# A change to a kernel

A Trainium2 kernel in raw Bass. Each change is traced through the code before it is run; then its result is given, and at the end why.

## The inputs

The reference program's inputs, by name, type and shape:

~~~text
L0_attn_x: float32 [8, 512, 256]
L0_attn_w_qkv: float32 [256, 768]
L0_attn_w_out: float32 [256, 256]
L0_attn_decay_param: float32 [16]
L0_ffn_router_w: float32 [32, 256]
L0_ffn_router_b: float32 [32]
L0_ffn_gate_w: float32 [32, 192, 256]
L0_ffn_up_w: float32 [32, 192, 256]
L0_ffn_down_w: float32 [32, 256, 192]
L0_ffn_shared_gate_w: float32 [192, 256]
L0_ffn_shared_up_w: float32 [192, 256]
L0_ffn_shared_down_w: float32 [256, 192]
~~~

## The kernel

This version passes the check below. Parts that the changes do not touch are left out, as marked.

~~~python
import concourse.bass as bass
from concourse import mybir
from contextlib import ExitStack
def moe_block(nc, x, w_qkv, w_out, decay_param, router_w, router_b, gate_w, up_w, down_w,
              shared_gate_w, shared_up_w, shared_down_w, w_late, out):
    f32, f16, i32, u32 = mybir.dt.float32, mybir.dt.float16, mybir.dt.int32, mybir.dt.uint32
    ALU = mybir.AluOpType
    ACT = mybir.ActivationFunctionType
    AX = mybir.AxisListType
    P = 128
    NB, S, H = x.shape
    T = NB * S
    NT = T // P
    TS = S // P
    HC = H // P
    HEADS = decay_param.shape[0]
    D = H // HEADS
    E, I, _ = gate_w.shape
    K = 4
    LN_EPS = 1e-5
    DEN_EPS = 1e-6
    IC = I - P
    GU = 2 * I
    GUW = HC * 2 * GU
    DNW = 4 * H
    EW = GUW + DNW
    NE = E + 1
    PREP = 3
    EARLY = PREP * NB
    ROUTED = T * K // P + E - 1
    TILES = NT + ROUTED
    ROUND = 4
    DEEP = 16
    XG = 7
    BATCH = 8
    LISTED = (ROUTED + BATCH - 1) // BATCH * BATCH
    CAP = T + P
    ROW = 2 * H + 32
    ID_AT, SHARE_AT, EXP_AT = 2 * H, 2 * H + 8, 2 * H + 16
    SCALE = 1.8
    xv = x.rearrange("b (j p) h -> b p j h", p=P)
    ctx = ExitStack()
    with ctx:
        def sb(name, shape, dt):
            return ctx.enter_context(nc.sbuf_tensor(name, shape, dt))
        def ps(name, shape, dt=f32):
            return ctx.enter_context(nc.psum_tensor(name, shape, dt))
        def sem(name):
            return ctx.enter_context(nc.semaphore(name))
        ACCS = 3
        xrow = nc.dram_tensor("xrow_scratch", [T, ROW // 2], f32, kind="Internal").ap()
        xlist = nc.dram_tensor("xlist_scratch", [E * CAP, ROW // 2], f32, kind="Internal").ap()
        acc = [nc.dram_tensor(f"acc{n}_scratch", [T + P, H], f32, kind="Internal").ap() for n in range(ACCS)]
# ... lines 54 to 57 left out
        pad_block = nc.dram_tensor("pad_scratch", [P, ROW // 2], f32, kind="Internal").ap()
# ... lines 59 to 61 left out
        W = sb("W", [P, NE * EW], f16)
        LATE = (NE - EARLY) * EW // 2
        late = W[:, EARLY * EW:NE * EW].bitcast(f32)
        ARENA = 8448
        arena = sb("arena", [P, ARENA], f32)[:, :]
        def carver(region, size):
            at = [0]
            def carve(words):
                a = at[0]
                at[0] += words
                assert at[0] <= size, (at[0], size)
                return region[:, a:at[0]]
            return carve
# ... lines 75 to 79 left out
        kphi = [carve(S) for _ in range(HC)]
        qks = [carve(S) for _ in range(HC)]
        qphi = [carve(S) for _ in range(HC)]
        ksum = [carve(S) for _ in range(HC)]
        kvsum = [carve(S) for _ in range(HC)]
        attn_words = carve(HC * S)
# ... lines 86 to 102 left out
        STAGES = 2
        PART_AT = [0, GU, 2 * GU, 2 * GU + 2 * H]
        PARTS = len(PART_AT) - 1
# ... lines 106 to 114 left out
        STAGED = PREP * (3 * H + HC * (I + IC))
# ... lines 116 to 139 left out
        before = sb("before", [P, P], f16)
# ... lines 141 to 153 left out
        LISTS = 4
# ... lines 155 to 167 left out
        head_sums = blockones.rearrange("p (h d) -> p h d", d=D)[:, :, 0]
        headsel = x1_sb[0:HEADS, 1, :]
        ones_row = x1_sb[0:1, 2, 0:P]
        rw_nat = x1_sb[0:E, 0, :]
        rb_row = x1_sb[0:1, 3, 0:E]
        psT = [ps(f"psT{n}", [P, 512]) for n in range(3)]
        psK = ps("psK", [P, S])
        psQ = ps("psQ", [P, S])
        psV = ps("psV", [P, S])
        psD = ps("psD", [P, 2, S])
        psX = [psT[0][:, 0:H].bitcast(f16), psT[1][:, 0:H].bitcast(f16)]
        psG = [psK, psQ]
        psN = [psK, psQ]
        psA = [bank[:, 0:3 * P // 2].bitcast(f16) for bank in (psV, psT[2])]
        psY = [psD[:, 0, 0:H], psD[:, 1, 0:H]]
        consts_loaded = sem("consts_loaded")
        wattn_loaded = sem("wattn_loaded")
        x_loaded = [sem(f"x_loaded{n}") for n in range(2)]
        residual_loaded = sem("residual_loaded")
        wstage_loaded = sem("wstage_loaded")
        x1_stored = sem("x1_stored")
        xrow_stored = sem("xrow_stored")
        setup_pool = sem("setup_pool")
        consts_made = sem("consts_made")
        setup_mm = sem("setup_mm")
        setup_act = sem("setup_act")
        setup_dve = sem("setup_dve")
        ln_stats = [sem(f"ln_stats{n}") for n in range(2)]
        ln_aggr = [sem(f"ln_aggr{n}") for n in range(2)]
        ln_vare = [sem(f"ln_vare{n}") for n in range(2)]
        ln_rstd = [sem(f"ln_rstd{n}") for n in range(2)]
        ln_less, ln_shift = sem("ln_less"), sem("ln_shift")
        xn_ready = sem("xn_ready")
        xn_transposed = sem("xn_transposed")
        xnT_ready = sem("xnT_ready")
        k_ready, q_ready, v_ready = sem("k_ready"), sem("q_ready"), sem("v_ready")
        k_acted, q_acted = sem("k_acted"), sem("q_acted")
        kphi_done, kv_done, ksum_done = sem("kphi_done"), sem("kv_done"), sem("ksum_done")
        qphi_done, kvsum_done = sem("qphi_done"), sem("kvsum_done")
        qks_done, qkv_done = sem("qks_done"), sem("qkv_done")
        den_ready = sem("den_ready")
        den_clipped, den_inverted = sem("den_clipped"), sem("den_inverted")
        rden_spread, rden_turned = sem("rden_spread"), sem("rden_turned")
        attn_done = sem("attn_done")
        proj_ready = sem("proj_ready")
        x1_done = sem("x1_done")
        xn2_ready = sem("xn2_ready")
        hi_done = sem("hi_done")
        split_done = sem("split_done")
        xn2_transposed = sem("xn2_transposed")
        xT2_ready = sem("xT2_ready")
        logits_ready = sem("logits_ready")
        logits_done = sem("logits_done")
        top_done = sem("top_done")
        topi_done = sem("topi_done")
        prep_transposed = sem("prep_transposed")
        prep_hi = sem("prep_hi")
        prep_lo = sem("prep_lo")
        ids_made, route_made = sem("ids_made"), sem("route_made")
        share_shifted, share_exp, share_done = sem("share_shifted"), sem("share_exp"), sem("share_done")
        exps_done, picks_made, taken_done, seen_done = sem("exps_done"), sem("picks_made"), sem("taken_done"), sem("seen_done")
        rank_ready, picks_ranked, rank_done, dest_done = sem("rank_ready"), sem("picks_ranked"), sem("rank_done"), sem("dest_done")
        pay_stored = sem("pay_stored")
        list_loaded = [sem(f"list_loaded{n}") for n in range(LISTS)]
        rows_listed = [sem(f"rows_listed{n}") for n in range(LISTS)]
        dump_stored, zeros_made, zeros_stored = sem("dump_stored"), sem("zeros_made"), sem("zeros_stored")
        chain = sem("chain")
        counts_ready, counts_kept, pads_made, pad_stored, pads_listed = sem("counts_ready"), sem("counts_kept"), sem("pads_made"), sem("pad_stored"), sem("pads_listed")
        owner_done, owner_turned, tables_done = sem("owner_done"), sem("owner_turned"), sem("tables_done")
        late_loaded = [[sem(f"late_loaded{n}_{p}") for p in range(PARTS)] for n in range(STAGES)]
        late_hi, late_lo = sem("late_hi"), sem("late_lo")
        xg_loaded = [sem(f"xg_loaded{c}") for c in range(XG)]
        y_kept = [sem(f"y_kept{c}") for c in range(ROUND)]
        y_stored = [sem(f"y_stored{c}") for c in range(ROUND)]
        x_turned, xT_done, share_picked, token_copied = sem("x_turned"), sem("xT_done"), sem("share_picked"), sem("token_copied")
        gu_ready, silu_done, a_done = sem("gu_ready"), sem("silu_done"), sem("a_done")
        a_hi_done, a_split = sem("a_hi_done"), sem("a_split")
        a_turned, aT_done = sem("a_turned"), sem("aT_done")
        y_ready, y_done = sem("y_ready"), sem("y_done")
# ... lines 247 to 249 left out
        def shared_tile(t):
            return 0 <= t < NT
        def routed_tile(t):
            return NT <= t < TILES
        def a_tile(t):
            return 0 <= t < TILES
        def listed(j):
            return rows_listed[j % LISTS], 16 * K * (j // LISTS + 1)
        LIST_FROM = [0, 0, 0] + [4 + 13 * n for n in range(NB - 2)] + [89]
        FETCHED = [(LIST_FROM[b] + 7) // K for b in range(NB + 2)]
        PADDED = [E * max(b - 1, 0) // (NB - 2) for b in range(NB + 1)]
        def y_sent(t):
            if shared_tile(t):
                return y_kept[t % ROUND], 16 * (t // ROUND + 1)
            return y_stored[t % ROUND], 16 * ((t - NT) // ROUND + 1)
        class Step:
            def __init__(self, b):
                self.b = b
                self.past, self.before, self.now, self.after = 2 <= b, 1 <= b <= NB, b < NB, b < NB - 1
        def steps(do):
            for b in range(NB + 1):
                do(Step(b))
        def wait_apart(eng, semaphore, value):
            eng.wait_ge(semaphore, value)
            nc.vector.memset(carrier[:, :], 0.0)
        SLOTS = [("prep", n) for n in range(6)] \
            + [("xn2", j) for j in range(TS)] + [("prep", n) for n in range(6, 9)]
        assert len(SLOTS) == 13
        ORDER = [("rank", 0)] + SLOTS
        def bank_at(kind, n):
            return 2 if kind == "rank" else SLOTS.index((kind, n)) % 3
        def bank_of(kind, n):
            return psT[bank_at(kind, n)]
        def evacuated(kind, n, b):
            if kind == "rank":
                return picks_ranked, b - 1
            if kind == "prep":
                return prep_lo, 9 * b + n + 1
            return xT2_ready, TS * (b - 1) + n + 1
        def there(kind, st):
            return {"rank": st.past, "prep": st.now, "xn2": st.before}[kind]
        def wait_bank(eng, kind, n, st):
            at = ORDER.index((kind, n))
            for b in range(st.b, -1, -1):
                for other in reversed(ORDER[:at] if b == st.b else ORDER):
                    if there(other[0], Step(b)) and bank_at(*other) == bank_at(kind, n):
                        eng.wait_ge(*evacuated(*other, b))
                        return
# ... lines 298 to 315 left out
        def staged(b):
            return 16 * (4 + 2 * PREP) * (b + 1) + 16 * 4
        LATE_N = NE - EARLY
        IN_LAST_PASS = STAGES * PARTS
        def late_part(t):
            k = t - 2 - (t - 2) // 4
            return divmod(IN_LAST_PASS + k, PARTS) if 2 <= t and t % 4 != 1 and IN_LAST_PASS + k < PARTS * LATE_N else None
        WS = 256.0
        @block.sync
        def _(sp):
            row_at = [[sp.alloc_register(f"row_at{half}_{n}") for n in range(BATCH)] for half in range(2)]
            row_of = [0] * TILES
            def rows_of(batch):
                sp.load(row_at[batch % 2], row_i[0:1, BATCH * batch:BATCH * (batch + 1)])
                for n, r in enumerate(row_at[batch % 2][0:ROUTED - BATCH * batch]):
                    row_of[NT + BATCH * batch + n] = sp.snap(r, min_val=0, max_val=E * CAP - P)
            def load_late(n, p):
                if n >= STAGES:
                    sp.wait_ge(late_lo, PARTS * (n - STAGES) + p + 1)
                sp.dma_start(stage[n % STAGES][p], w_late[n][:, PART_AT[p]:PART_AT[p + 1]]).then_inc(late_loaded[n % STAGES][p], 16)
# ... lines 336 to 359 left out
            def store_payload(b):
                sp.wait_ge(ids_made, b + 1)
                sp.wait_ge(share_done, b + 1)
                sp.dma_start(xrow_v[b][:, :, H:ROW // 2], payload).then_inc(pay_stored, 16)
            FIRST = XG
            def load_list(j):
                if j >= LISTS:
                    sp.wait_ge(*listed(j - LISTS))
                if j == 0:
                    sp.wait_ge(pad_stored, 16)
                sp.wait_ge(xrow_stored, 16 * (j // TS + 1))
                sp.wait_ge(pay_stored, 16 * (j // TS + 1))
                sp.dma_start(list_row[j % LISTS][:, :], xrow_tiles[j]).then_inc(list_loaded[j % LISTS], 16)
            def step(st):
                b = st.b
                if b >= 3:
                    for j in range(FETCHED[b], FETCHED[b] + 2):
                        load_list(j)
                if b == NB:
                    sp.wait_ge(prep_transposed, 9 * NB)
                    for n in range(STAGES):
                        for p in range(PARTS):
                            load_late(n, p)
                    sp.wait_ge(xn_ready, TS * NB)
                    for t in range(FIRST):
                        load_tile(t)
                if st.past:
                    store_payload(b - 2)
                if st.before:
                    sp.wait_ge(x1_done, 2 * b)
                    sp.dma_start(x1_v[b - 1], x1_sb).then_inc(x1_stored, 16)
                    sp.wait_ge(split_done, 2 * b)
                    sp.dma_start(xrow_v[b - 1][:, :, 0:H], row_words).then_inc(xrow_stored, 16)
                if st.now:
                    if not st.before:
                        sp.wait_ge(setup_mm, 1)
                    sp.dma_start(x1_sb, xv[b]).then_inc(residual_loaded, 16)
                if b == 1:
                    sp.wait_ge(pads_made, 1)
                    sp.dma_start(pad_block, pad_row).then_inc(pad_stored, 16)
                    sp.wait_ge(pad_stored, 16)
                if 1 <= b < NB - 1:
                    for e in range(PADDED[b], PADDED[b + 1]):
                        sp.dma_start(xlist_e[e, 0:P], pad_block).then_inc(pads_listed, 16)
                if b >= 2:
                    for j in range(FETCHED[b] + 2 if b >= 3 else 0, FETCHED[b + 1]):
                        load_list(j)
                if st.after:
                    sp.wait_ge(prep_transposed, 9 * b + 9)
                    load_experts(sp, b + 1)
                if b == 0:
                    for n in range(2):
                        sp.dma_start(acc[n][T:T + P], x[0, 0:P]).then_inc(dump_stored, 16)
            steps(step)
            AHEAD = XG - 1
# ... lines 415 to 434 left out
                    sp.dma_start(sums[b][n], acc_v[n][b]).then_inc(sums_loaded[b], 16)
            for b in range(NB):
                sp.wait_ge(sums_added, b + 1)
                sp.dma_start(out_v[b], sums[b][0]).then_inc(out_stored, 16)
            sp.wait_ge(out_stored, 16 * NB)
        def w_halves(e, part):
            off = 2 * part * GU if part < HC else GUW
            width = GU if part < HC else 2 * H
            return W[:, e * EW + off:e * EW + off + width], W[:, e * EW + off + width:e * EW + off + 2 * width], width
        @block.gpsimd
        def _(pool):
            nc.gpsimd.memset(ident32[:, :], 0.0).then_inc(setup_pool, 1)
            nc.gpsimd.memset(row_words, 0.0).then_inc(zeros_made, 1)
            nc.gpsimd.memset(headsel, 0.0).then_inc(setup_pool, 1)
            nc.gpsimd.memset(ones_row, 1.0).then_inc(consts_made, 1)
            nc.gpsimd.memset(mhalf[:, :], -0.5).then_inc(consts_made, 1)
            pool.wait_ge(setup_pool, 2)
            nc.gpsimd.affine_select(out=ident32[:, :], in_=ident32[:, :], compare_op=ALU.not_equal, fill=1.0,
                                    base=0, pattern=[[-1, P]], channel_multiplier=1).then_inc(consts_made, 1)
            hv = headsel.rearrange("p (h d) -> p h d", d=D)
            nc.gpsimd.affine_select(out=hv, in_=hv, compare_op=ALU.not_equal, fill=1.0,
                                    base=0, pattern=[[-1, HEADS], [0, D]], channel_multiplier=1).then_inc(consts_made, 1)
            pool.wait_ge(consts_made, 4)
            nc.gpsimd.tensor_copy(ident16[:, :], ident32[:, :]).then_inc(consts_made, 1)
            nc.gpsimd.iota(iota_i, [[1, E]], base=0, channel_multiplier=0).then_inc(setup_pool, 1)
            nc.gpsimd.iota(tiles_i[:, 0:2], [[P, 2]], base=0, channel_multiplier=1).then_inc(setup_pool, 1)
            nc.gpsimd.memset(before[:, :], 1.0).then_inc(setup_pool, 1)
            nc.gpsimd.memset(payload, 0.0).then_inc(route_made, 1)
            nc.gpsimd.memset(one16[:, :], 1.0).then_inc(route_made, 1)
            nc.gpsimd.memset(one[:, :], 1.0).then_inc(route_made, 1)
            nc.gpsimd.memset(seen[0][:, :, :], 1 / TS).then_inc(route_made, 1)
            pool.wait_ge(setup_pool, 5)
            nc.gpsimd.tensor_copy(iota_e[:, :], iota_i).then_inc(route_made, 1)
            nc.gpsimd.tensor_copy(row[:, :], tiles_i[:, 0:2]).then_inc(route_made, 1)
            nc.gpsimd.affine_select(out=before[:, :], in_=before[:, :], compare_op=ALU.is_ge, fill=0.0,
                                    base=-1, pattern=[[1, P]], channel_multiplier=-1).then_inc(route_made, 1)
            nc.gpsimd.memset(pad_row, 0.0).then_inc(setup_pool, 1)
            pool.wait_ge(setup_pool, 6)
            nc.gpsimd.iota(pad_row[:, ID_AT // 2:ID_AT // 2 + 1].bitcast(i32), [[0, 1]], base=T, channel_multiplier=1).then_inc(pads_made, 1)
            def k_sum_product(b, c):
                pool.wait_ge(qphi_done, HC * b + c + 1)
                pool.wait_ge(ksum_done, HC * b + c + 1)
                nc.gpsimd.tensor_tensor(qks[c], qphi[c], ksum[c], ALU.mult).then_inc(qks_done, 1)
            def kv_sum_product(b, c):
                pool.wait_ge(kvsum_done, HC * b + c + 1)
                nc.gpsimd.tensor_tensor(kvsum[c], qphi[c], kvsum[c], ALU.mult).then_inc(qkv_done, 1)
            def root(n, b):
                pool.wait_ge(ln_vare[n], b + 1)
                if n == 0 and b >= 1:
                    pool.wait_ge(xn_ready, TS * b)
                nc.gpsimd.tensor_tensor(rstd[n][:, :], vare[n][:, :], mhalf[:, :], ALU.pow).then_inc(ln_rstd[n], 1)
                if n == 0:
                    pool.wait_ge(ln_less, b + 1)
                    pool.wait_ge(ln_rstd[0], b + 1)
                    nc.gpsimd.tensor_tensor(shift, less, rstd[0][:, :], ALU.mult).then_inc(ln_shift, 1)
            def list_rows(a, z):
                for n in range(a, z):
                    j = n // K
                    if n % K == 0:
                        pool.wait_ge(list_loaded[j % LISTS], 16 * (j // LISTS + 1))
                        pool.wait_ge(dest_done, j // TS + 1)
                    nc.gpsimd.indirect_dma_start(xlist[:, :], bass.IndirectOffsetOnAxis(ap=dest[:, n:n + 1], axis=0),
                                                 list_row[j % LISTS][:, :], None).then_inc(rows_listed[j % LISTS], 16)
            def number_rows(b):
                if b >= 1:
                    pool.wait_ge(pay_stored, 16 * b)
                nc.gpsimd.iota(ids, [[P, TS], [0, 1]], base=P * TS * b, channel_multiplier=1).then_inc(ids_made, 1)
            def step(st):
                b = st.b
                def list_some(a, z):
                    if b >= 2:
                        list_rows(min(LIST_FROM[b] + a, LIST_FROM[b + 1]), min(LIST_FROM[b] + z, LIST_FROM[b + 1]))
                if st.past:
                    number_rows(b - 2)
                if b >= 3:
                    list_some(0, 3)
                if st.after:
                    root(0, b + 1)
                if b >= 3:
                    list_some(3, 6)
                if st.now:
                    k_sum_product(b, 0)
                if b >= 3:
                    list_some(6, 8)
                if st.before:
                    root(1, b - 1)
                if b >= 3:
                    list_some(8, 9)
                if st.before:
                    for h in range(2):
                        part = slice(2 * h, 2 * h + 2)
                        pool.wait_ge(hi_done, 2 * (b - 1) + h + 1)
                        nc.gpsimd.tensor_tensor(rows[:, part, H:2 * H], xn2[:, part], rows[:, part, 0:H], ALU.subtract).then_inc(split_done, 1)
                if st.now:
                    kv_sum_product(b, 0)
                if b >= 3:
                    list_some(9, 10)
                if st.now:
                    k_sum_product(b, 1)
                if b >= 3:
                    list_some(10, 12)
                if st.now:
                    kv_sum_product(b, 1)
                list_some(12 if b >= 3 else 0, 20)
            root(0, 0)
            steps(step)
            number_rows(NB - 1)
            list_rows(LIST_FROM[NB + 1], K * NT)
            pool.wait_ge(x1_stored, 16 * NB)
            pool.wait_ge(dump_stored, 16 * 2)
            pool.wait_ge(zeros_stored, 16 * (NB + 1))
            for t in range(NT - ROUND, NT):
                pool.wait_ge(*y_sent(t))
            for t in range(NT, TILES):
                pool.wait_ge(token_copied, t - NT + 1)
                pool.wait_ge(y_done, t + 1)
                if t - ACCS >= NT:
                    pool.wait_ge(*y_sent(t - ACCS))
                nc.gpsimd.indirect_dma_start(acc[t % ACCS][:, :], bass.IndirectOffsetOnAxis(ap=token[:, (t - NT) % DEEP:(t - NT) % DEEP + 1], axis=0),
                                             y_sb[t % ROUND], None, compute_op=ALU.add).then_inc(y_stored[t % ROUND], 16)
        @block.scalar
        def _(act):
            act.dma_start(decay_in[:, :], decay_param.rearrange("(h o) -> h o", o=1)).then_inc(consts_loaded, 16)
            act.dma_start(rb_row, router_b.rearrange("(o e) -> o e", o=1)).then_inc(consts_loaded, 16)
            act.dma_start(rw_nat, router_w).then_inc(consts_loaded, 16)
            act.dma_start(wout_sb, w_out.rearrange("(c p) n -> p c n", p=P)).then_inc(wattn_loaded, 16)
            act.wait_ge(setup_mm, 1)
            nc.scalar.activation(decay[:, :], psT[0][:, 0:HC], ACT.Exp, scale=-1.0).then_inc(setup_act, 1)
            nc.scalar.activation(blockones, psT[1][:, 0:P], ACT.Copy).then_inc(setup_act, 1)
            nc.scalar.activation(rb[:, :], psV[:, 0:E], ACT.Copy).then_inc(setup_act, 1)
            nc.scalar.activation(rwT[:, :, 0, :], psD[:, 0, 0:HC * E].rearrange("p (c e) -> p c e", c=HC), ACT.Copy).then_inc(setup_act, 1)
            def act_tile(t):
                if t == 0:
                    share_out(NB - 1)
                if a_tile(t):
                    act.wait_ge(gu_ready, t + 1)
                    if t >= 1:
                        act.wait_ge(a_done, t)
                    nc.scalar.activation(gate, psG[t % 2][:, 0:I], ACT.Silu, scale=1 / WS).then_inc(silu_done, 1)
                if a_tile(t - 1):
# ... lines 575 to 587 left out
                        act.wait_ge(share_picked, t - 2 - NT + 1)
                        nc.scalar.activation(y_sb[(t - 2) % ROUND], psY[t % 2], ACT.Copy, scale=share[:, (t - 2 - NT) % DEEP:(t - 2 - NT) % DEEP + 1]).then_inc(y_done, 1)
                    else:
                        nc.scalar.activation(y_sb[(t - 2) % ROUND], psY[t % 2], ACT.Copy, scale=1 / WS).then_inc(y_done, 1)
                if late_part(t):
                    if t == 2:
                        act.wait_ge(proj_ready, 2 * NB)
                        act.wait_ge(attn_done, HC * NB)
                    late_high(*late_part(t))
            def late_high(n, p):
                act.wait_ge(late_loaded[n % STAGES][p], 16 * (n // STAGES + 1))
                hi, _, _ = w_halves(EARLY + n, p)
                nc.scalar.activation(hi, stage[n % STAGES][p], ACT.Copy, scale=WS).then_inc(late_hi, 1)
            def share_out(b):
                act.wait_ge(share_shifted, b + 1)
                nc.scalar.activation(shares, shares, ACT.Exp).then_inc(share_exp, 1)
            def norm_in(b):
                act.wait_ge(ln_shift, b + 1)
                if b >= 1:
                    act.wait_ge(xn_transposed, HC * b)
                for j in range(TS):
                    nc.scalar.activation(xn[:, j], x_sb[b % 2][:, j], ACT.Identity, bias=shift[:, j:j + 1], scale=rstd[0][:, j:j + 1]).then_inc(xn_ready, 1)
            def xn_out(b):
                for c in range(HC):
                    act.wait_ge(xn_transposed, HC * b + c + 1)
                    nc.scalar.activation(xnT[:, c, :], psN[c][:, :], ACT.Copy).then_inc(xnT_ready, 1)
            def rows_hi(b, h):
                act.wait_ge(xn2_ready, TS * b + 2 * h + 2)
                nc.scalar.activation(rows[:, 2 * h:2 * h + 2, 0:H], xn2[:, 2 * h:2 * h + 2], ACT.Copy).then_inc(hi_done, 1)
            def prep_out(b, n):
                act.wait_ge(prep_transposed, 9 * b + n + 1)
                dst, _, width = w_halves(PREP * b + n // 3, n % 3)
                nc.scalar.activation(dst, bank_of("prep", n)[:, 0:width], ACT.Copy, scale=WS).then_inc(prep_hi, 1)
            def k_parts(b, c):
                act.wait_ge(k_ready, HC * b + c + 1)
                nc.scalar.activation(kv[c], psK[:, :], ACT.Exp)
                nc.scalar.activation(kphi[c], psK[:, :], ACT.Relu).then_inc(k_acted, 1)
            def q_parts(b, c):
                act.wait_ge(q_ready, HC * b + c + 1)
                nc.scalar.activation(qks[c], psQ[:, :], ACT.Exp)
                nc.scalar.activation(qphi[c], psQ[:, :], ACT.Relu).then_inc(q_acted, 1)
            def step(st):
                b = st.b
                if st.now:
                    k_parts(b, 0)
                if st.before:
                    act.wait_ge(den_inverted, b)
                    nc.scalar.activation(attn_words.rearrange("p (n d) -> p n d", d=D), rden[:, :].unsqueeze(2).to_broadcast([P, TS * HEADS, D]), ACT.Copy).then_inc(rden_spread, 1)
                if st.now:
                    q_parts(b, 0)
                if st.past:
                    share_out(b - 2)
                if b == NB:
                    for n in range(STAGES):
                        for p in range(PARTS):
                            late_high(n, p)
                if st.after:
                    norm_in(b + 1)
                if b + 2 < NB:
                    act.wait_ge(xn_ready, TS * (b + 1))
                    act.dma_start(x_sb[b % 2], xv[b + 2]).then_inc(x_loaded[b % 2], 16)
                if st.now:
                    k_parts(b, 1)
                    prep_out(b, 0)
                    q_parts(b, 1)
                    prep_out(b, 1)
                if st.before:
                    if b == 1:
                        act.wait_ge(zeros_stored, 16 * (NB + 1))
                    else:
                        act.wait_ge(xrow_stored, 16 * (b - 1))
                    rows_hi(b - 1, 0)
                if st.now:
                    prep_out(b, 2)
                if st.before:
                    rows_hi(b - 1, 1)
                if st.after:
                    xn_out(b + 1)
                if st.now:
                    prep_out(b, 3)
                    prep_out(b, 4)
                    prep_out(b, 5)
                if st.before:
                    for j in range(TS):
                        act.wait_ge(xn2_transposed, TS * (b - 1) + j + 1)
                        nc.scalar.activation(xT2[j % 2].rearrange("p s c t -> p (s c t)"),
                                             bank_of("xn2", j)[:, 0:H].bitcast(f16), ACT.Copy).then_inc(xT2_ready, 1)
                if st.now:
                    for n in range(6, 9):
                        prep_out(b, n)
# ... lines 678 to 683 left out
        def _(dve):
            def norm_stats(n, src, b):
                for j in range(TS):
                    nc.vector.bn_stats(stats[n][:, j], src[:, j]).then_inc(ln_stats[n], 1)
                wait_apart(dve, ln_stats[n], TS * b + TS)
                for j in range(TS):
                    nc.vector.bn_aggr(mv[n][:, j], stats[n][:, j]).then_inc(ln_aggr[n], 1)
                if n == 0 and b >= 1:
                    dve.wait_ge(ln_shift, b)
                wait_apart(dve, ln_aggr[n], TS * b + TS)
                nc.vector.tensor_scalar(vare[n][:, :], mv[n][:, :, 1], LN_EPS, None, ALU.add).then_inc(ln_vare[n], 1)
                if n == 0:
                    nc.vector.tensor_scalar(less, mv[0][:, :, 0], -1.0, None, ALU.mult).then_inc(ln_less, 1)
            dve.wait_ge(x_loaded[0], 16)
            norm_stats(0, x_sb[0], 0)
# ... lines 699 to 706 left out
            def norm(n, dst, src, b, done):
                dve.wait_ge(ln_rstd[n], b + 1)
                for j in range(TS):
                    nc.vector.tensor_scalar(dst[:, j], src[:, j], mv[n][:, j, 0:1], rstd[n][:, j:j + 1],
                                            ALU.subtract, ALU.mult).then_inc(done, 1)
            def phi(b, c):
                n = HC * b + c
                dve.wait_ge(k_acted, n + 1)
                nc.vector.scalar_tensor_tensor(kphi[c], kv[c], 1.0, kphi[c], ALU.min, ALU.add).then_inc(kphi_done, 1)
                dve.wait_ge(q_acted, n + 1)
                nc.vector.scalar_tensor_tensor(qphi[c], qks[c], 1.0, qphi[c], ALU.min, ALU.add).then_inc(qphi_done, 1)
            def k_sum(b, c):
                n = HC * b + c
                dve.wait_ge(kphi_done, n + 1)
                nc.vector.tensor_tensor_scan(ksum[c], decay[:, c:c + 1].to_broadcast([P, S]), kphi[c], 0.0, ALU.mult, ALU.add).then_inc(ksum_done, 1)
            def k_times_v(b, c):
                dve.wait_ge(v_ready, HC * b + c + 1)
                if not (isinstance(b, int) and b == 0):
                    dve.wait_ge(attn_done, HC * b)
                nc.vector.tensor_tensor(kv[c], psV[:, :], kphi[c], ALU.mult).then_inc(kv_done, 1)
            def kv_sum(b, c):
                dve.wait_ge(kv_done, HC * b + c + 1)
                nc.vector.tensor_tensor_scan(kvsum[c], decay[:, c:c + 1].to_broadcast([P, S]), kv[c], 0.0, ALU.mult, ALU.add).then_inc(kvsum_done, 1)
            def prep_out(b, n):
                dve.wait_ge(prep_hi, 9 * b + n + 1)
                hi, dst, width = w_halves(PREP * b + n // 3, n % 3)
                nc.vector.scalar_tensor_tensor(dst, bank_of("prep", n)[:, 0:width], WS, hi, ALU.mult, ALU.subtract).then_inc(prep_lo, 1)
            def step(st):
                b = st.b
# ... lines 736 to 745 left out
                if st.before:
                    for c in range(HC):
                        if c == 0:
                            dve.wait_ge(rden_turned, b)
                            dve.wait_ge(qkv_done, HC * b)
                        nc.vector.tensor_tensor(attnT[:, c, :], kvsum[c], psD[:, c, :], ALU.mult).then_inc(attn_done, 1)
                if st.past:
                    count_rows(b - 2)
                if st.now:
                    phi(b, 0)
                    k_sum(b, 0)
                    k_times_v(b, 0)
                if st.before:
                    for h in range(2):
                        if h == 0:
                            dve.wait_ge(residual_loaded, 16 * b)
                        dve.wait_ge(proj_ready, 2 * (b - 1) + h + 1)
                        nc.vector.tensor_tensor(x1_sb[:, 2 * h:2 * h + 2], psD[:, h, :].rearrange("p (j h) -> p j h", h=H),
                                                x1_sb[:, 2 * h:2 * h + 2], ALU.add).then_inc(x1_done, 1)
                    dve.wait_ge(x1_done, 2 * b)
                    norm_stats(1, x1_sb, b - 1)
                if st.past:
                    rank_picks(b - 2)
                    place(b - 2)
                if st.now:
                    for n in range(2):
                        prep_out(b, n)
                if b == NB:
                    for m in range(2):
                        late_low(*divmod(m, PARTS))
                if st.before:
                    dve.wait_ge(x1_stored, 16 * b)
                    norm(1, xn2, x1_sb, b - 1, xn2_ready)
                if st.now:
                    kv_sum(b, 0)
                    prep_out(b, 2)
                    phi(b, 1)
                    for n in range(3, 6):
                        prep_out(b, n)
                    k_sum(b, 1)
                    k_times_v(b, 1)
                    kv_sum(b, 1)
                if b == NB:
                    dve.wait_ge(split_done, 2 * NB)
                    for m in range(2, STAGES * PARTS):
                        late_low(*divmod(m, PARTS))
                if st.before:
                    dve.wait_ge(logits_ready, TS * b)
                    nc.vector.tensor_tensor(logits[:, :, :], psD[:, 0, 0:TS * E].rearrange("p (j e) -> p j e", e=E),
                                            rb[:, :].unsqueeze(1).to_broadcast([P, TS, E]), ALU.add).then_inc(logits_done, 1)
                if st.now:
                    for n in range(6, 9):
                        prep_out(b, n)
                if st.before:
                    wait_apart(dve, logits_done, b + 1)
                    for j in range(TS):
                        nc.vector.max(top8[:, j], logits[:, j]).then_inc(top_done, 1)
                    wait_apart(dve, top_done, TS * b)
                    for j in range(TS):
                        nc.vector.max_index(idx8[:, j], top8[:, j], logits[:, j]).then_inc(topi_done, 1)
            links = [0]
            def link(instruction):
                links[0] += 1
                instruction.then_inc(chain, 1)
                dve.wait_ge(chain, links[0])
            def choose(b):
                v = nc.vector
                if b >= 1:
                    dve.wait_ge(pay_stored, 16 * b)
                v.tensor_tensor(shares, top8[:, :, 0:K], top8[:, :, 0:1].to_broadcast([P, TS, K]), ALU.subtract).then_inc(share_shifted, 1)
                dve.wait_ge(topi_done, TS * (b + 1))
                v.tensor_copy(row_experts, idx8[:, :, 0:K]).then_inc(exps_done, 1)
            def count_rows(b):
                v = nc.vector
                dve.wait_ge(exps_done, b + 1)
                v.tensor_tensor(picks_v, iota_e[:, :].unsqueeze(1).unsqueeze(1).to_broadcast([P, TS, K, E]),
                                row_experts.unsqueeze(3).to_broadcast([P, TS, K, E]), ALU.is_equal).then_inc(picks_made, 1)
                dve.wait_ge(picks_made, b + 1)
                link(v.tensor_tensor(paired, picks_v[:, :, 0:2], picks_v[:, :, 2:K], ALU.add))
                v.tensor_tensor(taken[:, :, :], paired[:, :, 0], paired[:, :, 1], ALU.add).then_inc(taken_done, 1)
                dve.wait_ge(taken_done, b + 1)
                v.tensor_tensor(seen[(b + 1) % 2][:, :, :], seen[b % 2][:, :, :], taken[:, :, :], ALU.add).then_inc(seen_done, 1)
# ... lines 828 to 830 left out
            def rank_picks(b):
                v = nc.vector
                dve.wait_ge(rank_ready, b + 1)
                v.tensor_tensor(ranked_v, picks_v, bank_of("rank", 0)[:, 0:TS * E].rearrange("p (j e) -> p j e", j=TS).unsqueeze(2).to_broadcast([P, TS, K, E]),
                                ALU.mult).then_inc(picks_ranked, 1)
                dve.wait_ge(picks_ranked, b + 1)
                v.tensor_reduce(rank[:, :], ranked.rearrange("p (n e) -> p n e", e=E), AX.X, ALU.add).then_inc(rank_done, 1)
            def place(b):
                v = nc.vector
                dve.wait_ge(rank_done, b + 1)
                v.scalar_tensor_tensor(dest[:, TS * K * b:TS * K * (b + 1)].rearrange("p (j k) -> p j k", k=K), row_experts, float(CAP), rank[:, :].rearrange("p (j k) -> p j k", k=K),
                                       ALU.mult, ALU.add).then_inc(dest_done, 1)
                dve.wait_ge(share_exp, b + 1)
                link(v.tensor_reduce(share_sum[:, :], shares, AX.X, ALU.add))
                link(v.reciprocal(share_sum[:, :], share_sum[:, :]))
                v.scalar_tensor_tensor(shares, shares, SCALE / WS, share_sum[:, :].unsqueeze(2).to_broadcast([P, TS, K]),
                                       ALU.mult, ALU.mult).then_inc(share_done, 1)
            def count_tiles():
                v = nc.vector
                dve.wait_ge(counts_ready, 1)
                v.tensor_copy(counts[:, :], psD[:, 0, 0:E]).then_inc(counts_kept, 1)
                dve.wait_ge(counts_kept, 1)
                link(v.tensor_scalar(tiles_i[:, :], counts[:, :], -1.0, None, ALU.add))
                link(v.tensor_scalar(tiles_i[:, :], tiles_i[:, :], P.bit_length() - 1, None, ALU.arith_shift_right))
            def end_tiles():
                v = nc.vector
                v.scalar_tensor_tensor(at_end[:, :], iota_e[:, :], float(CAP), counts[:, :], ALU.mult, ALU.add)
                link(v.tensor_copy(tiles[:, :], tiles_i[:, :]))
                link(v.tensor_tensor_scan(tile_end[:, :], one[:, :].to_broadcast([P, E]), tiles[:, :], 0.0, ALU.mult, ALU.add))
                link(v.scalar_tensor_tensor(at_end[:, :], tile_end[:, :], -float(P), at_end[:, :], ALU.mult, ALU.add))
                link(v.tensor_tensor(step_up[:, 0:E - 1], at_end[:, 1:E], at_end[:, 0:E - 1], ALU.subtract))
            def own_tiles(n):
                v = nc.vector
                link(v.tensor_scalar(ended[n][:, :], tile_end[:, :], row[:, n:n + 1], None, ALU.is_le, ALU.add, accum_out=owner[:, n:n + 1]))
                link(v.tensor_tensor(ended[n][:, 0:E - 1], ended[n][:, 0:E - 1], step_up[:, 0:E - 1], ALU.mult))
                link(v.tensor_reduce(first[:, n:n + 1], ended[n][:, 0:E - 1], AX.X, ALU.add))
            def place_tiles():
                v = nc.vector
                link(v.scalar_tensor_tensor(first[:, :], row[:, :], float(P), first[:, :], ALU.mult, ALU.add))
                link(v.tensor_scalar(first[:, :], first[:, :], at_end[:, 0:1], None, ALU.add))
                v.scalar_tensor_tensor(first_row[:, :], owner[:, :], float(E), first[:, :], ALU.is_lt, ALU.mult).then_inc(owner_done, 1)
            def tables_out():
                v = nc.vector
                dve.wait_ge(owner_turned, 1)
                link(v.tensor_copy(owner_all[:, :], psD[:, 0, 0:LISTED]))
                v.tensor_scalar(owner_i[:, :], owner_all[0:1, :], float(E - 1), float(EW), ALU.min, ALU.mult).then_inc(tables_done, 1)
                v.tensor_copy(row_i[:, :], psD[0:1, 0, LISTED:2 * LISTED]).then_inc(tables_done, 1)
            def turn_out(t):
                dve.wait_ge(x_turned, t + 1)
                nc.vector.tensor_copy(xT[t % 2].rearrange("p s c t -> p (s c t)"), psX[t % 2]).then_inc(xT_done, 1)
            def share_pick(t):
                if routed_tile(t):
                    if t - NT >= DEEP:
                        dve.wait_ge(y_done, t - DEEP + 1)
                        dve.wait_ge(*y_sent(t - DEEP))
                    n = (t - NT) % DEEP
                    came = xg[t % XG]
                    nc.vector.tensor_copy(token[:, n:n + 1], came[:, ID_AT:ID_AT + 2].bitcast(i32)).then_inc(token_copied, 1)
                    nc.vector.scalar_tensor_tensor(matched[:, n * K:(n + 1) * K], came[:, EXP_AT:EXP_AT + 2 * K].bitcast(f32), owner_all[:, t - NT:t - NT + 1],
                                                   came[:, SHARE_AT:SHARE_AT + 2 * K].bitcast(f32), ALU.is_equal, ALU.mult,
                                                   accum_out=share[:, n:n + 1]).then_inc(share_picked, 1)
            def dve_tile(t):
# ... lines 893 to 900 left out
                if a_tile(t):
                    dve.wait_ge(silu_done, t + 1)
                    nc.vector.scalar_tensor_tensor(act32[t % 2], psG[t % 2][:, I:GU], 1 / WS, gate, ALU.mult, ALU.mult).then_inc(a_done, 1)
                if a_tile(t + 1):
                    share_pick(t + 1)
# ... lines 906 to 923 left out
            def late_low(n, p):
                dve.wait_ge(late_hi, PARTS * n + p + 1)
                hi, lo, _ = w_halves(EARLY + n, p)
                nc.vector.scalar_tensor_tensor(lo, stage[n % STAGES][p], WS, hi, ALU.mult, ALU.subtract).then_inc(late_lo, 1)
            dve.wait_ge(route_made, 7)
            steps(step)
# ... lines 930 to 937 left out
        def _(pe):
# ... lines 939 to 947 left out
            def xn_in(b):
                pe.wait_ge(xn_ready, TS * b + TS)
                for c in range(HC):
                    if b >= 1:
                        pe.wait_ge((k_acted, q_acted)[c], HC * b)
                    for j in range(TS):
                        last = nc.tensor.transpose(psN[c][:, j * P:(j + 1) * P], xn[:, j, c * P:(c + 1) * P], ident32[:, :])
                    last.then_inc(xn_transposed, 1)
# ... lines 956 to 983 left out
            def count():
                pe.wait_ge(seen_done, NB)
                pe.wait_ge(logits_done, NB + 1)
                for j in range(TS):
                    last = nc.tensor.matmul(psD[:, 0, 0:E], ones16, seen[NB % 2][:, j, :], start=(j == 0), stop=(j == TS - 1))
                last.then_inc(counts_ready, 1)
            def turn_owners():
                pe.wait_ge(owner_done, 1)
                for n in range(2):
                    width = min(P, LISTED - n * P)
                    nc.tensor.matmul(psD[:, 0, n * P:n * P + width], owner[:, n:n + 1].to_broadcast([P, P]), ident32[:, 0:width], start=True, stop=True)
                    last = nc.tensor.transpose(psD[0:1, 0, LISTED + n * P:LISTED + (n + 1) * P], first_row[:, n:n + 1], ident32[:, :])
                last.then_inc(owner_turned, 1)
            def turn_in(t):
                pe.wait_ge(xg_loaded[t % XG], 16 * (t // XG + 1))
                for n in range(2 * HC):
                    last = nc.tensor.transpose(psX[t % 2][:, n * P:(n + 1) * P], xg[t % XG][:, n * P:(n + 1) * P], ident16[:, :])
                last.then_inc(x_turned, 1)
            expert_at = [[pe.alloc_register(f"expert_at{half}_{n}") for n in range(BATCH)] for half in range(2)]
            at_of = [0] * TILES
            def experts_of(batch):
                pe.load(expert_at[batch % 2], owner_i[0:1, BATCH * batch:BATCH * (batch + 1)])
                for n, r in enumerate(expert_at[batch % 2][0:ROUTED - BATCH * batch]):
                    at_of[NT + BATCH * batch + n] = pe.snap(r, min_val=0, max_val=(E - 1) * EW)
            def weights(t, off, width, height=P):
                if shared_tile(t):
                    return W[0:height, off:off + width]
                return W[0:height, bass.ds(at_of[t] + (EW + off), width)]
# ... lines 1012 to 1060 left out
            def hold_clock(n, bank=psV[:, :]):
                for _ in range(n):
                    nc.tensor.matmul(bank, ident16[:, :], W[:, 0:S], start=True, stop=True)
            def project(dst, st, c, which, acted, ready):
                n = HC * st.b + c
                if not (isinstance(n, int) and n == 0):
                    pe.wait_ge(acted, n)
                for h in range(HC):
                    last = nc.tensor.matmul(dst[:, :], wqkv_sb[:, h, which * H + c * P:which * H + (c + 1) * P], xnT[:, h, :],
                                            start=(h == 0), stop=(h == HC - 1))
                last.then_inc(ready, 1)
            def step(st):
# ... lines 1073 to 1080 left out
                if st.before:
                    den(b)
                if st.now:
                    project(psQ, st, 0, 0, q_acted, q_ready)
                if b == NB:
                    hold_clock(8)
                if st.before:
# ... lines 1088 to 1091 left out
                    last.then_inc(rden_turned, 1)
                if st.now:
                    project(psV, st, 0, 2, kv_done, v_ready)
                if b == NB:
# ... lines 1096 to 1104 left out
                if st.past:
                    rank_rows(b - 2)
                if st.now:
                    project(psK, st, 1, 1, k_acted, k_ready)
                    prep_in(st, 0)
# ... lines 1110 to 1113 left out
                if st.after:
                    xn_in(b + 1)
                if st.now:
                    for n in range(3, 6):
                        prep_in(st, n)
                if b == NB:
                    hold_clock(34)
                elif st.after:
                    pe.wait_ge(xnT_ready, HC * (b + 1) + HC)
                    project(psK, Step(b + 1), 0, 1, k_acted, k_ready)
                else:
                    pe.wait_ge(x1_done, 2 * b)
                    hold_clock(8, psD[:, 1, :])
                if st.before:
                    for j in range(TS):
                        if j % 2 == 0:
                            pe.wait_ge(split_done, 2 * (b - 1) + j // 2 + 1)
                        wait_bank(pe, "xn2", j, st)
                        bank = bank_of("xn2", j)[:, 0:H].bitcast(f16)
                        for s in range(2):
                            for c in range(HC):
                                last = nc.tensor.transpose(bank[:, (s * HC + c) * P:(s * HC + c + 1) * P],
                                                           rows[:, j, s * H + c * P:s * H + (c + 1) * P], ident16[:, :])
                        last.then_inc(xn2_transposed, 1)
                        if j >= 1:
                            route(b, j - 1)
                    route(b, TS - 1)
                if st.now:
                    for n in range(6, 9):
                        prep_in(st, n)
            def route(b, j):
                pe.wait_ge(xT2_ready, TS * (b - 1) + j + 1)
                if j == 0:
                    pe.wait_ge(x1_done, 2 * b)
                n = 0
                for sx, sw in ((0, 0), (0, 1), (1, 0)):
                    for c in range(HC):
                        last = nc.tensor.matmul(psD[:, 0, j * E:(j + 1) * E], xT2[j % 2][:, sx, c, :], rwT[:, c, sw, :],
                                                start=(n == 0), stop=(n == 3 * HC - 1))
                        n += 1
                last.then_inc(logits_ready, 1)
            def den(b):
                pe.wait_ge(qks_done, HC * b)
                pe.wait_ge(logits_done, b)
                for c in range(HC):
                    for j in range(TS):
                        n = j * HEADS + c * P // D
                        last = nc.tensor.matmul(psD[:, 0, n:n + P // D], qks[c][:, j * P:(j + 1) * P], head_sums, start=True, stop=True)
                last.then_inc(den_ready, 1)
            xn_in(0)
            pe.wait_ge(setup_dve, 3)
            pe.wait_ge(wattn_loaded, 32)
            pe.wait_ge(route_made, 7)
            steps(step)
            for t in range(TILES + 2):
                pe_tile(t)
_INS = ['L0_attn_x', 'L0_attn_w_qkv', 'L0_attn_w_out', 'L0_attn_decay_param', 'L0_ffn_router_w', 'L0_ffn_router_b',
        'L0_ffn_gate_w', 'L0_ffn_up_w', 'L0_ffn_down_w', 'L0_ffn_shared_gate_w', 'L0_ffn_shared_up_w', 'L0_ffn_shared_down_w']
_OUTS = [((8, 512, 256), 'float32')]
def laid_out(gate, up, down):
    import numpy as _np
    n, i, h = gate.shape
    gu = _np.concatenate([gate, up], axis=1).reshape(n, 2 * i, h // 128, 128).transpose(0, 3, 2, 1).reshape(n, 128, -1)
    turned = down.transpose(0, 2, 1)
    return _np.concatenate([gu, turned[:, :128], _np.concatenate([turned[:, 128:], turned[:, 128:]], axis=1)], axis=2)
def kernel(**inputs):
    import numpy as _np
    import concourse.bacc as _bacc
    from concourse import mybir as _mybir
    from concourse.bass_utils import run_bass_kernel_spmd as _run
    given = {name: _np.asarray(inputs[name]) for name in _INS}
    given['w_late'] = laid_out(*[given[f'L0_ffn_{n}_w'][23:] for n in ('gate', 'up', 'down')])
    nc = _bacc.Bacc("TRN2", target_bir_lowering=False, num_devices=1)
    arrays, args = {}, []
    for name in _INS + ['w_late']:
        a = _np.ascontiguousarray(given[name])
        arrays[f"in_{name}_dram"] = a
        args.append(nc.dram_tensor(f"in_{name}_dram", a.shape, _mybir.dt.from_np(a.dtype), kind="ExternalInput").ap())
    for i, (shape, dtype) in enumerate(_OUTS):
        dt = _mybir.dt.from_np(_np.dtype(dtype))
        args.append(nc.dram_tensor(f"out_{i}_dram", shape, dt, kind="ExternalOutput").ap())
    moe_block(nc, *args)
# ... lines 1196 to 1199 left out
~~~

## The check

Each version is built for the chip and then run in the instruction-level simulator with its race detector on. The run must end, and the outputs must be finite and agree with the reference within bounds. A version can fail by a data race, a semaphore race, a deadlock, NaN or inf, wrong values, a read of memory that it has not written, or a refusal by the build. The simulator fills memory that was never written with NaN and refuses most reads of bytes that still belong to an earlier tile.

## Change 1, to the kernel above

~~~diff
--- before.py
+++ after.py
@@ -204,7 +204,7 @@
         k_acted, q_acted = sem("k_acted"), sem("q_acted")
         kphi_done, kv_done, ksum_done = sem("kphi_done"), sem("kv_done"), sem("ksum_done")
         qphi_done, kvsum_done = sem("qphi_done"), sem("kvsum_done")
-        qks_done, qkv_done = sem("qks_done"), sem("qkv_done")
+        qks_done, qks_made, qkv_done = sem("qks_done"), sem("qks_made"), sem("qkv_done")
         den_ready = sem("den_ready")
         den_clipped, den_inverted = sem("den_clipped"), sem("den_inverted")
         rden_spread, rden_turned = sem("rden_spread"), sem("rden_turned")
@@ -471,10 +471,10 @@
             nc.gpsimd.memset(pad_row, 0.0).then_inc(setup_pool, 1)
             pool.wait_ge(setup_pool, 6)
             nc.gpsimd.iota(pad_row[:, ID_AT // 2:ID_AT // 2 + 1].bitcast(i32), [[0, 1]], base=T, channel_multiplier=1).then_inc(pads_made, 1)
-            def k_sum_product(b, c):
-                pool.wait_ge(qphi_done, HC * b + c + 1)
-                pool.wait_ge(ksum_done, HC * b + c + 1)
-                nc.gpsimd.tensor_tensor(qks[c], qphi[c], ksum[c], ALU.mult).then_inc(qks_done, 1)
+            def k_sum_product(b):
+                pool.wait_ge(qphi_done, HC * b + 1)
+                pool.wait_ge(ksum_done, HC * b + 1)
+                nc.gpsimd.tensor_tensor(qks[0], qphi[0], ksum[0], ALU.mult).then_inc(qks_done, 1)
             def kv_sum_product(b, c):
                 pool.wait_ge(kvsum_done, HC * b + c + 1)
                 nc.gpsimd.tensor_tensor(kvsum[c], qphi[c], kvsum[c], ALU.mult).then_inc(qkv_done, 1)
@@ -513,7 +513,7 @@
                 if b >= 3:
                     list_some(3, 6)
                 if st.now:
-                    k_sum_product(b, 0)
+                    k_sum_product(b)
                 if b >= 3:
                     list_some(6, 8)
                 if st.before:
@@ -528,11 +528,7 @@
                 if st.now:
                     kv_sum_product(b, 0)
                 if b >= 3:
-                    list_some(9, 10)
-                if st.now:
-                    k_sum_product(b, 1)
-                if b >= 3:
-                    list_some(10, 12)
+                    list_some(9, 12)
                 if st.now:
                     kv_sum_product(b, 1)
                 list_some(12 if b >= 3 else 0, 20)
@@ -624,6 +620,8 @@
                 nc.scalar.activation(kphi[c], psK[:, :], ACT.Relu).then_inc(k_acted, 1)
             def q_parts(b, c):
                 act.wait_ge(q_ready, HC * b + c + 1)
+                if b >= 1:
+                    act.wait_ge(qkv_done, HC * (b - 1) + c + 1)
                 nc.scalar.activation(qks[c], psQ[:, :], ACT.Exp)
                 nc.scalar.activation(qphi[c], psQ[:, :], ACT.Relu).then_inc(q_acted, 1)
             def step(st):
@@ -783,6 +781,8 @@
                     for n in range(3, 6):
                         prep_out(b, n)
                     k_sum(b, 1)
+                    dve.wait_ge(ksum_done, HC * b + HC)
+                    nc.vector.tensor_tensor(qks[1], qphi[1], ksum[1], ALU.mult).then_inc(qks_made, 1)
                     k_times_v(b, 1)
                     kv_sum(b, 1)
                 if b == NB:
@@ -1153,7 +1153,8 @@
                         n += 1
                 last.then_inc(logits_ready, 1)
             def den(b):
-                pe.wait_ge(qks_done, HC * b)
+                pe.wait_ge(qks_done, b)
+                pe.wait_ge(qks_made, b)
                 pe.wait_ge(logits_done, b)
                 for c in range(HC):
                     for j in range(TS):
~~~

### Trace

1. The hunks in order.
   - Hunk 1 adds semaphore `qks_made`.
   - Hunk 2 makes `k_sum_product(b)` handle index 0 only, with waits `HC * b + 1` on `qphi_done` and `ksum_done`.
   - Hunk 3 has the Pool call it with one argument.
   - Hunk 4 drops the Pool product for index 1 and merges `list_some(9, 10)` and `list_some(10, 12)` into `list_some(9, 12)`.
   - Hunk 5 makes `q_parts` wait on `qkv_done` at `HC * (b - 1) + c + 1` for b >= 1.
   - Hunk 6 has the Vector engine wait for `ksum_done` and write `qks[1]` from `qphi[1]` and `ksum[1]`.
   - Hunk 7 makes `den(b)` wait for `qks_done >= b` and `qks_made >= b`.

2. Sizes. The input is (8, 512, 256), so NB = 8, S = 512, H = 256, HC = 2, TS = 4. The printed semaphore declarations come to about 128 before the change; the few left-out ones include `sums_loaded`, `sums_added` and `out_stored`. The Trainium skill's overview gives 256 on the core, of which some are reserved, and one more should fit. No buffer grows.

3. Is the new operation legal? The inputs `qphi[1]` and `ksum[1]` and the output `qks[1]` come from `carve(S)`: f32, 128 partitions from partition 0, in SBUF. Both inputs start in the same quadrant, so the two-input hang condition does not arise. The output exactly overlaps neither input.

4. Counts at `den`. Step b = 1 needs `qks_done >= 1`, from the Pool's product of b = 0, and `qks_made >= 1`, from the Vector product of b = 0. Step b = 4 needs four of each, given by b = 0..3. Step b = 8 needs eight of each, and both producers sit under `st.now`, so they run for b = 0..7. Each semaphore has one incrementing engine in program order, so no wait can be met by a different increment. The only printed wait on `qks_done` is this one.

5. Are the inputs of the new product complete? `ksum[1]` comes from `k_sum(b, 1)`, which brings `ksum_done` to 2b + 2. The new wait asks for `HC * b + HC` = 2b + 2, so that read is covered. The skill's Vector page warns that the pipeline drain does not protect a same-engine read after write, so `qphi[1]` needs attention: nothing on this engine waits for `qphi_done`. Its writer in `phi(b, 1)` precedes three `prep_out` operations and the scan. The engine queue is strict FIFO, and the wait is for completion of the later scan. The passing code rests on the same relation with numbers: `end_tiles` writes `at_end` with no increment, links two later operations, then reads `at_end`. The write is complete before the product.

6. Writers and old readers of `qks[1]` within step b. `Exp` writes it on the Scalar engine, followed by `Relu` with `q_acted`. `phi(b, 1)` waits `dve.wait_ge(q_acted, n + 1)` with n = 2b + 1, so Exp is complete. `phi` reads `qks[1]`, and the new product overwrites it afterwards on the same engine, behind the completed scan. Both pairs are ordered.

7. Next overwrite of `qks`. In step b + 1, PE runs `den(b + 1)`, then `project(psQ, st, 0, ...)`; the projection for index 1 is in left-out lines. For index 0, `q_ready` comes from a matmul after `den`, and matmuls complete in order. For index 1, `q_ready` must reach 2(b + 1) + 2, which requires a projection beyond the index 0 one. Hence Exp follows the reads of `den`, which themselves follow `qks_made`. The new product's reads of `qphi[1]` are also ahead of the next Relu.

8. What did the removed Pool product order? It stood after `kv_sum_product(b, 0)`, so old `qks_done = 2b + 2` also told PE that the Pool had finished reading `qphi[0]`. The new `qks_done >= b + 1` comes from before that product. Could Relu of b + 1 then overwrite `qphi[0]` early? The new wait in `q_parts(b + 1, 0)` is `qkv_done >= 2b + 1`, exactly `kv_sum_product(b, 0)`. For index 1 it is 2b + 2, exactly `kv_sum_product(b, 1)`. For b + 1 = 1 the values are 1 and 2; for b + 1 = 7 they are 13 and 14. Both close.

9. The removed product also waited on `qphi_done` for index 1 ahead of `kv_sum_product(b, 1)`. That Pool operation now waits only for `kvsum_done >= 2b + 2`. The scan with that increment is issued after `phi(b, 1)` on the FIFO Vector engine, so its completion covers `qphi[1]`.

10. `ksum[0]` is read by the Pool at b and overwritten by `k_sum(b + 1, 0)`. Before that, the Vector engine executes `dve.wait_ge(qkv_done, HC * b)`, in step b + 1 with value 2b + 2. That increment follows the index 0 product on the Pool. `ksum[1]` has its reader and next writer both on the Vector engine, with that engine's semaphore chains between them.

11. Other buffers that the old count might have covered. The Pool subtraction in step b - 1 reads `xn2`, and Vector `norm(1, ...)` rewrites it in step b. The Vector wait for `qkv_done >= 2b` names the last product of Pool step b - 1, which lies behind the subtraction. Also `norm` waits for `ln_rstd[1] >= b`, made in Pool step b. `kv[1]` and `kphi[1]` are read on the Vector engine; the next `k_parts(b, 1)` needs a PE projection that comes after `rden_turned`, behind `rden_spread` and `den_inverted` of step b, hence after those reads. `rows` is handed on through `split_done` and `xrow_stored`, both untouched.

12. Can the new Scalar wait close a cycle? At b = 3, `q_parts(3, 0)` wants `qkv_done >= 5`, Pool step 2, index 0. That needs `kvsum_done >= 5` from Vector step 2, whose `prep_out` inputs are Scalar step 2. `q_parts(3, 1)` wants 6, also Pool step 2. Pool list work ahead of it there is absent, since `list_some` runs last at b = 2. At b = 5 the wanted value is 10, in Pool step 4, behind list rows 17..28. Those need `dest_done` up to 2, already met at step 3, and lists that SP loads by its step 4. SP's payload store there needs `share_done` from Vector step 4, which needs `share_out(2)` in Scalar step 4. Every printed dependency stays in step 4 or earlier.

13. Forward direction: Pool `k_sum_product(b)` needs `phi(b, 0)`, which needs `q_parts(b, 0)`, which needs Pool step b - 1. That is earlier in the Pool's own stream. The new Vector wait is on its preceding scan, so it always ends.

14. List work: `list_some(9, 12)` at b = 3 issues rows 13, 14, 15, the same as before. Only `k_sum_product(b, 1)` no longer stands between them, and the `n % K == 0` waits remain inside `list_rows`.

15. Left-out lines of the Vector and PE `step` contain the denominator code and the index 1 projections of Q and V; the printed semaphore counts constrain their position enough for the points above. The arithmetic is the same f32 multiply. The riskiest access is the Relu overwrite of `qphi[0]` while the Pool may still read it, closed by `act.wait_ge(qkv_done, HC * (b - 1) + c + 1)`. No fault has been found, and the forecast is a pass, with residual doubt about orderings in left-out code.

Verdict before the run: it passes the check (chance of passing: 88 in 100).

### Result

The version passed the check. It also gave the right result on a Trainium2 chip.

## Why change 1 passed

A near version failed with a data race:

~~~text
RaceCondition: Single-core race (core 0)
WRITE(W) without proper synchronization with prior op READ(W) which is Pool instruction #31, but this WRITE is only synchronized with Pool instructions through #30.
Prior Instruction I-2093 :  PL TensorTensor wait:S[kvsum_done]>=1 out=[dt.float32@W_set+38912:[[42240, 128], [1, 512]]] in=[dt.float32@W_set+36864:[[42240, 128], [1, 512]], dt.float32@W_set+38912:[[42240, 128], [1, 512]]] op=AluOpType.mult  update:S[qkv_done]++1
Current Instruction I-3719 : ACT Activation out=[dt.float32@W_set+36864:[[42240, 128], [1, 512]]] in=[dt.float32@psQ_set:[[512, 128], [1, 512]], 0, 1, 0] func=ActivationFunctionType.Relu  update:S[q_acted]++1
~~~

From that version to this one:

~~~diff
--- before.py
+++ after.py
@@ -621,4 +621,6 @@
             def q_parts(b, c):
                 act.wait_ge(q_ready, HC * b + c + 1)
+                if b >= 1:
+                    act.wait_ge(qkv_done, HC * (b - 1) + c + 1)
                 nc.scalar.activation(qks[c], psQ[:, :], ACT.Exp)
                 nc.scalar.activation(qphi[c], psQ[:, :], ACT.Relu).then_inc(q_acted, 1)
~~~

The easiest place to break was `qphi[0]`. The Pool reads it in `kv_sum_product(b, 0)`, and the Scalar engine's `Relu` in `q_parts(b + 1, 0)` overwrites it. The deciding rule, in the message and the code, is that a later write on another engine must be ordered after the read itself.

In the kernel before the change, `k_sum_product(b, 1)` stood behind that read on the Pool, and `den` waited for `qks_done` at `HC * b`. That count vouched for the read on the way PE, `q_ready`, Scalar. With the product moved to the Vector engine, `qks_done >= b` comes from `k_sum_product`, issued before the read.

The near version lacks only the `qkv_done` wait. Its message names I-2093, the Pool multiply waiting on `kvsum_done>=1` and reading offset 36864, against I-3719, the `Relu` writing 36864. These are index 0 of b = 0 and, as the value and offset imply, `q_parts(1, 0)`. The write was ordered through Pool #30 only, the read being #31; #30 is likely the index 0 k product.

`act.wait_ge(qkv_done, HC * (b - 1) + c + 1)` asks for 1 there, which is exactly that multiply's increment. For index 1 it asks for 2.

The trace in hindsight. Step 8 decided it: it found that the removed Pool product had covered the read of `qphi[0]`, and that the new wait replaces that cover with 2b + 1 for index 0; for index 1, whose read came after the removed product, it asks for 2b + 2. The near version's race is the same pair. Step 7 leaned on the left-out placing of the index 1 projection of Q, and the `kv[1]` part of step 11 on the left-out denominator code, and step 15 says so. The pass settles those doubts for the simulator, as it does the cycle that step 12 looked for. The right result on the chip is reported separately and shows no such failure there.

To carry over. When an instruction is moved off an engine's queue, list the earlier reads on that queue that its completion count also vouched for, and check that each later overwrite on another engine has a wait reaching those reads.
